# A change to a kernel

A Trainium2 kernel in Tile. Each change is traced through the code before it is run; then its result is given, and at the end why.

## The kernel

This version passes the check below.

~~~python
from contextlib import ExitStack
import concourse.bass as bass
import concourse.tile as tile
from concourse import mybir
from concourse.bass import ds, ts
from concourse.masks import make_identity
from concourse._compat import with_exitstack
F32 = mybir.dt.float32
BF16 = mybir.dt.bfloat16
I32 = mybir.dt.int32
AF = mybir.ActivationFunctionType
ALU = mybir.AluOpType
AX = mybir.AxisListType
PSUM = bass.MemoryType.PSUM
DRAM = bass.MemoryType.DRAM
ENG = mybir.EngineType
P = 128
TB = 512
NS = TB // P
EPS = 1e-5
C_SCAN = 8.0
F32_MAX = 3.4028234e38
TOPK = 2
MAGIC = 0x5F3759DF
ROW = 132
@with_exitstack
def adaln_block_kernel(
    ctx: ExitStack,
    tc: tile.TileContext,
    x: bass.AP,
    head: bass.AP,
    wmod: bass.AP,
    rw1: bass.AP,
    tail: bass.AP,
    w1: bass.AP,
    w2: bass.AP,
    out: bass.AP,
):
    nc = tc.nc
    B, T, D = x.shape
    E, HC = w2.shape[1:3]
    HID = HC * P
    BS = (head.shape[1] - B - 1) // 2
    NH = D // BS
    N = B * T
    NB = N // TB
    BPB = T // TB
    NT = N // P
    NCH = 2 * B
    CT = NT // NCH
    BPC = NB // NCH
    R = N + P
    END = E * R
    assert D == P and T % TB == 0 and HID % P == 0 and B == 2
    def tiles_of(tokens, whole):
        rows_ = TOPK * tokens
        return -(-(rows_ - E * (P - 1)) // P) if whole else (rows_ + E * (P - 1)) // P
    HAVE = [tiles_of((c + 1) * CT * P, c + 1 < NCH) for c in range(NCH)]
    LIST = [h - l for l, h in zip([0] + HAVE, HAVE)]
    NF = tiles_of(N - CT * P, False)
    xf = x.flatten_outer_dims().rearrange("(t p) d -> p t d", p=P)
    outf = out.flatten_outer_dims().rearrange("(t p) d -> p t d", p=P)
    const = ctx.enter_context(tc.tile_pool(name="const", bufs=1))
    tok = ctx.enter_context(tc.tile_pool(name="tok", bufs=1))
    small = ctx.enter_context(tc.tile_pool(name="small", bufs=2))
    work = ctx.enter_context(tc.tile_pool(name="work", bufs=2))
    rec = ctx.enter_context(tc.tile_pool(name="rec", bufs=5))
    ffn = ctx.enter_context(tc.tile_pool(name="ffn", bufs=3))
    dram = ctx.enter_context(tc.tile_pool(name="dram", bufs=1, space=DRAM))
    p_h = ctx.enter_context(tc.tile_pool(name="p_h", bufs=3, space=PSUM))
    p_o = ctx.enter_context(tc.tile_pool(name="p_o", bufs=2, space=PSUM))
    p_t = ctx.enter_context(tc.tile_pool(name="p_t", bufs=3, space=PSUM))
    head_sb = const.tile([P, B + 1 + 2 * BS], F32, name="head_sb")
    nc.sync.dma_start(head_sb, head)
    cond_sb, ap_sb = head_sb[:, :B], head_sb[:, B : B + 1]
    wg = head_sb[:, B + 1 :].rearrange("p (j e) -> p j e", j=2)
    x_sb = tok.tile([P, NT, D], F32, name="x_sb")
    wmod_sb = const.tile([P, 6 * D], F32, name="wmod_sb")
    for blk in range(NB):
        nc.sync.dma_start(x_sb[:, ts(blk, NS), :], xf[:, ts(blk, NS), :])
        if blk == 0:
            nc.sync.dma_start(wmod_sb, wmod)
    rw1_sb = const.tile([P, HID], F32, name="rw1_sb")
    nc.sync.dma_start(rw1_sb, rw1)
    tail_sb = const.tile([P, HC + HC * E + E], F32, name="tail_sb")
    nc.sync.dma_start(tail_sb, tail)
    rb1_sb = tail_sb[:, :HC]
    rb2_sb = tail_sb[:, HC + HC * E :]
    rw2_sb = const.tile([P, HC, 32], F32, name="rw2_sb")
    nc.gpsimd.memset(rw2_sb, 0.0)
    nc.gpsimd.tensor_copy(
        rw2_sb[:, :, :E], tail_sb[:, HC : HC + HC * E].rearrange("p (c e) -> p c e", c=HC)
    )
    WC = HID + HC + D
    wc_sb = const.tile([P, E, WC], F32, name="wc_sb")
    nc.sync.dma_start(wc_sb, w1)
    w2_sb = const.tile([P, E, HC, D], F32, name="w2_sb")
    nc.sync.dma_start(w2_sb, w2)
    ident = const.tile([P, P], F32, name="ident")
    make_identity(nc, ident)
    mask = const.tile([P, NH, BS], F32, name="mask")
    nc.gpsimd.memset(mask, 1.0)
    nc.gpsimd.affine_select(
        out=mask, in_=mask, pattern=[[-BS, NH], [0, BS]], compare_op=ALU.is_ge,
        fill=0.0, base=0, channel_multiplier=1,
    )
    nc.gpsimd.affine_select(
        out=mask, in_=mask, pattern=[[BS, NH], [0, BS]], compare_op=ALU.is_ge,
        fill=0.0, base=BS - 1, channel_multiplier=-1,
    )
    def iota_f(name, shape, pattern, base, mult):
        t = const.tile(shape, F32, name=name)
        nc.gpsimd.iota(
            t, pattern=pattern, base=base, channel_multiplier=mult,
            allow_small_or_imprecise_dtypes=True,
        )
        return t
    NLM = -(-max(LIST) // 4) * 4
    eidx = iota_f("eidx", [P, E], [[1, E]], -E, 0)
    ebase = iota_f("ebase", [P, E], [[R, E]], 0, 0)
    iidx = iota_f("iidx", [1, NLM], [[1, NLM]], 0, 0)
    irow = iota_f("irow", [1, NLM], [[P, NLM]], 0, 0)
    didx = const.tile([P, NT, TOPK], I32, name="didx")
    nc.gpsimd.iota(
        didx, pattern=[[TOPK * P, NT], [1, TOPK]], base=0, channel_multiplier=TOPK
    )
    scratch = const.tile([P, 1], F32, name="scratch")
    tiny = const.tile([P, 1], F32, name="tiny")
    nc.vector.memset(tiny, 1e-30)
    mhalf = const.tile([P, 1], F32, name="mhalf")
    nc.vector.memset(mhalf, -0.5)
    ones_f = const.tile([P, P], F32, name="ones_f")
    nc.vector.memset(ones_f, 1.0)
    ones_b = const.tile([P, P], BF16, name="ones_b")
    nc.vector.memset(ones_b, 1.0)
    after = const.tile([P, P], BF16, name="after")
    nc.gpsimd.memset(after, -1.0)
    nc.gpsimd.affine_select(
        out=after, in_=after, pattern=[[-1, P]], compare_op=ALU.is_ge,
        fill=0.0, base=0, channel_multiplier=1,
    )
    carry = const.tile([P, E, CT], F32, name="carry")
    nc.vector.memset(carry, 1.0)
    nc.vector.memset(carry[:, :, 0:1], 0.0)
    pad = const.tile([P, ROW], F32, name="pad")
    nc.gpsimd.memset(pad, 0.0)
    nowhere = const.tile([P, 1], I32, name="nowhere")
    nc.gpsimd.iota(nowhere, pattern=[[0, 1]], base=TOPK * N, channel_multiplier=0)
    nc.gpsimd.tensor_copy(pad[:, D : D + 1].bitcast(I32), nowhere)
    wbd = const.tile([P, 2, NH, BS], F32, name="wbd")
    for j in range(2):
        nc.gpsimd.tensor_tensor(
            wbd[:, j], mask, wg[:, j, :].unsqueeze(1).to_broadcast([P, NH, BS]), ALU.mult
        )
    class Pinned:
        def __init__(self, engine):
            self.engine = engine
        def __getattr__(self, name):
            f = getattr(self.engine, name)
            return lambda *args, **kw: tc.keep_in_program_order(f(*args, **kw))
    V, G, S, M = (Pinned(e) for e in (nc.vector, nc.gpsimd, nc.scalar, nc.tensor))
    act = S.activation
    def weave(*chains):
        chains = list(chains)
        while chains:
            for ch in list(chains):
                if next(ch, ch) is ch:
                    chains.remove(ch)
    def run(chain):
        for _ in chain:
            pass
    SA, CA, GA, SB, CB, GB = range(6)
    act(scratch, tiny, AF.Exp)
    sc = const.tile([P, B], F32, name="sc")
    act(sc, cond_sb, AF.Tanh, scale=0.5)
    mod = const.tile([P, 6, B], F32, name="mod")
    hga = const.tile([P, B], F32, name="hga")
    pm = p_t.tile([P, 6, B], F32, tag="pt", name="pm")
    G.tensor_scalar(sc, sc, 0.5, 0.5, ALU.mult, ALU.add)
    G.tensor_tensor(sc, sc, cond_sb, ALU.mult)
    for j in range(6):
        M.matmul(pm[:, j, :], wmod_sb[:, ts(j, D)], sc, start=True, stop=True)
    def modulation():
        S.copy(mod, pm)
        for j in (CA, CB):
            G.tensor_scalar(mod[:, j, :], mod[:, j, :], 1.0, 1.0, ALU.mult, ALU.add)
    def last_gates():
        for j in (GA, GB):
            sgn = small.tile([P, B], F32, tag="sgn", name=f"sgn_{j}")
            yield V.tensor_scalar(sgn, mod[:, j, :], 0.0, 2.0, ALU.is_ge, ALU.mult)
            mag = small.tile([P, B], F32, tag="mag", name=f"mag_{j}")
            yield V.scalar_tensor_tensor(
                mag, mod[:, j, :], -1.0, mod[:, j, :], ALU.mult, ALU.max
            )
            yield V.tensor_scalar_max(mag, mag, 0.25)
            yield V.scalar_tensor_tensor(mod[:, j, :], sgn, -1.0, mag, ALU.add, ALU.mult)
            if j == GA:
                yield V.tensor_scalar_mul(hga, mod[:, GA, :], 0.5)
    gbb = const.tile([P, B, D], F32, name="gbb")
    def spread():
        for b in range(B):
            dg = small.tile([P, P], F32, tag="dg", name=f"dg_{b}")
            nc.vector.tensor_scalar_mul(dg, ident, mod[:, GB, b : b + 1])
            pg = p_t.tile([P, D], F32, tag="pt", name="pg")
            nc.tensor.matmul(pg, ones_f, dg, start=True, stop=True)
            nc.scalar.copy(gbb[:, b, :], pg)
    rate = const.tile([P, 3], F32, name="rate")
    def rates():
        av = small.tile([P, 1], F32, tag="av", name="av")
        yield V.scalar_tensor_tensor(av, ap_sb, -1.0, ap_sb, ALU.mult, ALU.max)
        u = small.tile([P, 1], F32, tag="u", name="u")
        act(u, av, AF.Exp, scale=-1.0)
        z = small.tile([P, 1], F32, tag="z", name="z")
        yield V.tensor_scalar_add(z, u, 2.0)
        yield V.reciprocal(z, z)
        yield V.tensor_mul(z, z, u)
        z2 = small.tile([P, 1], F32, tag="z2", name="z2")
        yield V.tensor_mul(z2, z, z)
        poly = small.tile([P, 1], F32, tag="poly", name="poly")
        yield V.tensor_scalar(poly, z2, 1.0 / 15, 1.0 / 13, ALU.mult, ALU.add)
        for k in (11, 9, 7, 5, 3, 1):
            yield V.tensor_scalar(poly, poly, z2, 1.0 / k, ALU.mult, ALU.add)
        yield V.tensor_mul(poly, poly, z)
        yield V.tensor_scalar_mul(poly, poly, 2.0)
        yield V.scalar_tensor_tensor(poly, ap_sb, 0.0, poly, ALU.max, ALU.add)
        yield V.tensor_scalar_mul(rate[:, 0:1], poly, -C_SCAN / 2)
        yield V.tensor_scalar_mul(rate[:, 1:2], poly, C_SCAN / 4)
        yield V.tensor_scalar_add(rate[:, 2:3], rate[:, 1:2], 1e-30)
    rows = [
        tok.tile([P, CT, TOPK, ROW], F32, name=f"rows_{c}") for c in range(NCH)
    ]
    xs = dram.tile([END + P, ROW], F32, name="xs")
    ys = dram.tile([TOPK * N, D], F32, name="ys")
    def apart(ins, *groups, joins=None):
        for group in groups:
            tc.declare_no_dep(ins.ins, group=group, reason="distinct rows")
        if joins is not None:
            tc.add_to_no_dep_group(joins, ins.ins)
    def xs_groups(lo):
        return [f"xs{c}" for c in range(lo, NCH + 1)]
    written = [[] for _ in range(NCH + 1)]
    def behind(ins, others):
        for other in others:
            tc.add_manual_dep(
                ins.ins, other.ins.name,
                mybir.DependencyInfo(mybir.DependencyClass.Sync, mybir.DependencyReason.DATA),
                reason="rows of a tile",
            )
    for c in range(NCH):
        for k in range(TOPK):
            nc.gpsimd.tensor_copy(
                rows[c][:, :, k, D].bitcast(I32), didx[:, ts(c, CT), k]
            )
            nc.gpsimd.memset(rows[c][:, :, k, D + 2 :], 0.0)
    written[NCH].append(nc.sync.dma_start(xs[END:, :], pad))
    apart(written[NCH][-1], joins=f"xs{NCH}")
    mv1 = tok.tile([P, NT, 2], F32, name="mv1")
    rstd1 = tok.tile([P, NT], F32, name="rstd1")
    nmr1 = tok.tile([P, NT], F32, name="nmr1")
    mv2 = tok.tile([P, NT, 2], F32, name="mv2")
    rstd2 = tok.tile([P, NT], F32, name="rstd2")
    def stats(src, mv):
        sts = [small.tile([P, 6], F32, tag="bnst", name="bnst", bufs=8) for _ in range(NS)]
        for s in range(NS):
            yield V.bn_stats(sts[s], src[:, s, :])
        for s in range(NS):
            yield V.bn_aggr(mv[:, s, :], sts[s])
    def inv_std(mv, rstd):
        n = mv.shape[1]
        def tmp(tag):
            return small.tile([P, n], F32, tag=f"{tag}{n}", name=tag)
        v, y, t, w = tmp("nv"), tmp("ny"), tmp("nt"), tmp("nw")
        yield V.tensor_scalar_add(v, mv[:, :, 1], EPS)
        yi = y.bitcast(I32)
        yield V.tensor_single_scalar(yi, v.bitcast(I32), 1, ALU.arith_shift_right)
        yield V.tensor_scalar(yi, yi, -1.0, float(MAGIC), ALU.mult, ALU.add)
        yield V.tensor_mul(t, y, y)
        yield V.scalar_tensor_tensor(t, t, -0.5, v, ALU.mult, ALU.mult)
        yield V.scalar_tensor_tensor(y, t, 1.5, y, ALU.add, ALU.mult)
        yield V.tensor_mul(t, y, y)
        yield V.tensor_mul(w, t, v)
        yield V.tensor_scalar(t, w, 0.375, -1.25, ALU.mult, ALU.add)
        yield V.tensor_mul(t, t, w)
        yield V.scalar_tensor_tensor(rstd, t, 1.875, y, ALU.add, ALU.mult)
    def inv_std_g(mv, rstd):
        n = mv.shape[1]
        v = small.tile([P, n], F32, tag=f"gv{n}", name="gv")
        G.tensor_scalar(v, mv[:, :, 1], 1.0, EPS, ALU.mult, ALU.add)
        G.tensor_tensor(rstd, v, mhalf.to_broadcast([P, n]), ALU.pow)
    def evac_mod(dst, pt, b, js, jc):
        return act(
            dst, pt, AF.Identity, bias=mod[:, js, b : b + 1], scale=mod[:, jc, b : b + 1]
        )
    hw, ga, tau, ta, txs = {}, {}, {}, {}, {}
    def stats_in(b, k):
        blk = b * BPB + k
        return stats(x_sb[:, ts(blk, NS), :], mv1[:, ts(blk, NS), :])
    def root_in(b, ks):
        sl = slice((b * BPB + ks[0]) * NS, (b * BPB + ks[-1] + 1) * NS)
        inv_std_g(mv1[:, sl, :], rstd1[:, sl])
    xns = {}
    def norm_in(b, k, eng):
        if eng is G:
            sl = ts(b * BPB + k, NS)
            G.tensor_tensor(nmr1[:, sl], mv1[:, sl, 0], rstd1[:, sl], ALU.mult)
            G.tensor_scalar(nmr1[:, sl], nmr1[:, sl], -1.0, 0.0, ALU.mult, ALU.add)
        xns[b, k] = xn = work.tile([P, NS, D], F32, tag="xn", name="xn", bufs=4)
        for s in range(NS):
            t = (b * BPB + k) * NS + s
            if eng is V:
                yield V.tensor_scalar(
                    xn[:, s, :], x_sb[:, t, :], mv1[:, t, 0:1], rstd1[:, t : t + 1],
                    ALU.subtract, ALU.mult,
                )
            else:
                yield G.tensor_scalar(
                    xn[:, s, :], x_sb[:, t, :], rstd1[:, t : t + 1], nmr1[:, t : t + 1],
                    ALU.mult, ALU.add,
                )
    def enter(b, k):
        pt = p_t.tile([P, TB], F32, tag="pt", name="pt_n")
        xn = xns.pop((b, k))
        for s in range(NS):
            M.transpose(pt[:, ts(s, P)], xn[:, s, :], ident)
        hw[b, k] = rec.tile([P, TB], F32, tag="hw", name="hw")
        evac_mod(hw[b, k], pt, b, SA, CA)
    def gates(b, k):
        px = p_h.tile([P, TB], F32, tag="ph", name="px")
        M.matmul(
            px, wbd[:, 0].rearrange("p h e -> p (h e)"), hw[b, k], start=True, stop=True
        )
        pa = p_h.tile([P, TB], F32, tag="ph", name="pa")
        M.matmul(
            pa, wbd[:, 1].rearrange("p h e -> p (h e)"), hw[b, k], start=True, stop=True
        )
        tx = work.tile([P, TB], F32, tag="tx", name="tx")
        act(tx, px, AF.Tanh, scale=0.5)
        ta[b, k] = work.tile([P, TB], F32, tag="ta", name="ta")
        act(ta[b, k], pa, AF.Tanh, scale=0.5)
        txs[b, k] = tx
    def gated(b, k):
        g, tx = hga[:, b : b + 1], txs.pop((b, k))
        G.tensor_scalar(tx, tx, g, g, ALU.mult, ALU.add)
        G.tensor_tensor(hw[b, k], tx, hw[b, k], ALU.mult)
    def decay(b, k):
        ga[b, k] = rec.tile([P, TB], F32, tag="ga", name="ga")
        act(ga[b, k], ta[b, k], AF.Exp, bias=rate[:, 0:1], scale=rate[:, 0:1])
        tau[b, k] = rec.tile([P, TB], F32, tag="tau", name="tau")
        act(tau[b, k], ta[b, k], AF.Tanh, bias=rate[:, 2:3], scale=rate[:, 1:2])
    def drive(b, k):
        V.scalar_tensor_tensor(hw[b, k], ga[b, k], 1.0, hw[b, k], ALU.add, ALU.mult)
    def root(b, k):
        return act(tau[b, k], tau[b, k], AF.Sqrt)
    ends, pys = {}, {}
    def recur(b, k):
        yield V.tensor_mul(hw[b, k], hw[b, k], tau[b, k])
        y = work.tile([P, TB], F32, tag="y", name="y")
        yield V.tensor_tensor_scan(
            y, ga[b, k], hw[b, k],
            0.0 if k == 0 else ends[b][:, TB - 1 : TB], ALU.mult, ALU.add,
        )
        ends[b] = y
        pys[b, k] = p_o.tile([P, NS, D], F32, tag="po", name="pt_y")
        for s in range(NS):
            M.transpose(pys[b, k][:, s, :], y[:, ts(s, P)], ident)
    h2, prs = {}, {}
    def stats_out(b, k):
        blk = b * BPB + k
        x2 = x_sb[:, ts(blk, NS), :]
        yield V.tensor_add(x2, x2, pys.pop((b, k)))
        yield from stats(x2, mv2[:, ts(blk, NS), :])
    def root_out(b, k):
        blk = b * BPB + k
        f = inv_std_g if b == 0 else inv_std
        return f(mv2[:, ts(blk, NS), :], rstd2[:, ts(blk, NS)])
    def norm_out(b, k):
        pt = prs[b, k] = p_t.tile([P, TB], F32, tag="pt", name="pt_r")
        for s in range(NS):
            t = (b * BPB + k) * NS + s
            xn = work.tile([P, D], F32, tag="xn2", name="xn2", bufs=6)
            yield V.tensor_scalar(
                xn, x_sb[:, t, :], mv2[:, t, 0:1], rstd2[:, t : t + 1],
                ALU.subtract, ALU.mult,
            )
            M.transpose(pt[:, ts(s, P)], xn, ident)
    def modulate(b, k):
        h2[b, k] = work.tile([P, TB], F32, tag="h2", name="h2", bufs=4)
        evac_mod(h2[b, k], prs.pop((b, k)), b, SB, CB)
    logits = tok.tile([P, NT, E], F32, name="logits")
    def route(b, k):
        blk = b * BPB + k
        pl = p_o.tile([P, P], F32, tag="po", name="pl")
        for c in range(HC):
            ph = p_h.tile([P, TB], F32, tag="ph", name="ph_r")
            nc.tensor.matmul(ph, rw1_sb[:, ts(c, P)], h2[b, k], start=True, stop=True)
            r = ffn.tile([P, TB], F32, tag="r", name="r", bufs=4)
            act(r, ph, AF.Silu, bias=rb1_sb[:, c : c + 1])
            for s in range(NS):
                nc.tensor.matmul(
                    pl[ts(s, 32), :], rw2_sb[:, c, :], r[:, ts(s, P)],
                    start=(c == 0), stop=(c == HC - 1),
                )
        pt = p_t.tile([P, NS, D], F32, tag="pt", name="pt_b")
        for s in range(NS):
            nc.tensor.transpose(pt[:, s, :], h2[b, k][:, ts(s, P)], ident)
        rw = rows[blk // BPC][:, ts(blk % BPC, NS), :, :D]
        nc.scalar.copy(rw, pt.unsqueeze(2).to_broadcast([P, NS, TOPK, D]))
        lT = ffn.tile([P, P], F32, tag="lT", name="lT", bufs=2)
        nc.scalar.copy(lT, pl)
        pt = p_t.tile([P, NS, 32], F32, tag="pt", name="pt_l")
        nc.tensor.transpose(pt.rearrange("p s e -> p (s e)"), lT, ident)
        nc.vector.tensor_tensor(
            logits[:, ts(blk, NS), :], pt[:, :, :E],
            rb2_sb.unsqueeze(1).to_broadcast([P, NS, E]), ALU.add,
        )
    nexts = [ebase]
    def dispatch(c):
        lg = logits[:, ts(c, CT), :]
        full = [P, CT, E]
        def wide(v):
            return v.unsqueeze(2).to_broadcast(full)
        eb = eidx.unsqueeze(1).to_broadcast(full)
        def tmp(tag, shape=full, dt=F32):
            return small.tile(shape, dt, tag=tag, name=f"{tag}_{c}")
        def pick(src, k):
            m = tmp(f"m{k}", [P, CT])
            nc.vector.tensor_reduce(m, src, AX.X, ALU.max)
            eq = tmp(f"eq{k}")
            nc.vector.tensor_tensor(eq, src, wide(m), ALU.is_equal)
            nc.vector.tensor_tensor(eq, eq, eb, ALU.mult)
            first = tmp(f"first{k}", [P, CT])
            nc.vector.tensor_reduce(first, eq, AX.X, ALU.min)
            oh = tmp(f"oh{k}")
            nc.vector.tensor_tensor(oh, wide(first), eb, ALU.is_equal)
            return m, oh
        m1, oh1 = pick(lg, 1)
        rest = tmp("rest")
        nc.vector.tensor_scalar(rest, oh1, -2.0, 1.0, ALU.mult, ALU.add)
        nc.vector.scalar_tensor_tensor(rest, rest, F32_MAX, lg, ALU.mult, ALU.min)
        m2, oh2 = pick(rest, 2)
        df = tmp("df", [P, CT])
        nc.vector.tensor_sub(df, m1, m2)
        nc.scalar.activation(df, df, AF.Tanh, scale=0.5)
        ohb = tmp("ohb", [P, E, CT], BF16)
        nc.vector.tensor_tensor(ohb.rearrange("p e t -> p t e"), oh1, oh2, ALU.add)
        pc = p_t.tile([P, 2, E, CT], F32, tag="pt", name="pc")
        for j, m in enumerate((ones_b, after)):
            nc.tensor.matmul(
                pc[:, j].rearrange("p e t -> p (e t)"), m,
                ohb.rearrange("p e t -> p (e t)"), start=True, stop=True,
            )
        run = tmp("run", [P, E, CT])
        nc.vector.tensor_tensor_scan(
            run.rearrange("p e t -> p (e t)"), carry.rearrange("p e t -> p (e t)"),
            pc[:, 0].rearrange("p e t -> p (e t)"), 0.0, ALU.mult, ALU.add,
        )
        pos = tmp("pos", [P, E, CT])
        nc.vector.tensor_tensor(pos, run, pc[:, 1], ALU.add)
        nc.vector.tensor_tensor(
            pos, pos, nexts[c].unsqueeze(2).to_broadcast([P, E, CT]), ALU.add
        )
        slot = const.tile([P, TOPK, CT], I32, name=f"slot_{c}")
        for k, oh in enumerate((oh1, oh2)):
            sel = tmp(f"sel{k}")
            nc.vector.tensor_tensor(sel, oh, pos.rearrange("p e t -> p t e"), ALU.mult)
            sf = tmp(f"sf{k}", [P, CT])
            nc.vector.tensor_reduce(sf, sel, AX.X, ALU.add)
            nc.vector.tensor_copy(slot[:, k, :], sf)
            nc.vector.tensor_scalar(
                rows[c][:, :, k, D + 1], df, 0.5 - k, 0.5, ALU.mult, ALU.add
            )
        nx = const.tile([P, E], F32, name=f"next_{c + 1}")
        nc.vector.tensor_tensor(nx, nexts[c], run[:, :, CT - 1], ALU.add)
        nexts.append(nx)
        for t in range(CT):
            for k in range(TOPK):
                pending.append((c, t, k, slot))
    pending = []
    def scatter(n):
        for c, t, k, slot in pending[:n]:
            st = G.indirect_dma_start(
                out=xs[:, :],
                out_offset=bass.IndirectOffsetOnAxis(ap=slot[:, k, t : t + 1], axis=0),
                in_=rows[c][:, t, k, :], in_offset=None,
                bounds_check=END - 1, oob_is_err=False,
            )
            apart(st, *xs_groups(0), "loads", joins=f"xs{c}")
            written[c].append(st)
        del pending[:n]
    def values(ap, engines, lo, hi):
        _, v = nc.values_load_multi_w_load_instructions(
            ap, engines=engines, min_val=lo, max_val=hi,
            skip_runtime_bounds_check_because="counts are bounded by the tokens",
        )
        return v
    one = [1, E]
    def fresh(tag, shape=one, dt=F32):
        return small.tile(shape, dt, tag="list_" + tag, name="list_" + tag, bufs=1)
    def counts(c, tag):
        n = fresh(tag)
        nc.vector.tensor_sub(n, nexts[c + 1][0:1, :], ebase[0:1, :])
        return n
    def tiles(n, round_up, tag):
        ti = fresh(tag + "i", dt=I32)
        nc.vector.tensor_scalar_add(ti, n, float(P - 1) if round_up else 0.0)
        nc.vector.tensor_single_scalar(ti, ti, P.bit_length() - 1, ALU.arith_shift_right)
        t = fresh(tag)
        nc.vector.tensor_copy(t, ti)
        return t
    def listing(avail, start, n, tag):
        S = avail.shape[1]
        NL = -(-n // 4) * 4
        upto = fresh(tag + "u", [1, S])
        nc.vector.tensor_tensor_scan(upto, ones_f[0:1, :S], avail, 0.0, ALU.mult, ALU.add)
        jump = fresh(tag + "j", [1, S])
        nc.vector.tensor_sub(jump, start[:, 1:], start[:, :S])
        nc.vector.scalar_tensor_tensor(jump, avail, -float(P), jump, ALU.mult, ALU.add)
        full = [1, NL, S]
        past = fresh(tag + "p", full)
        nc.vector.tensor_tensor(
            past, upto.unsqueeze(1).to_broadcast(full),
            iidx[:, :NL].unsqueeze(2).to_broadcast(full), ALU.is_le,
        )
        seg = fresh(tag + "s", [1, NL])
        nc.vector.tensor_reduce(seg, past, AX.X, ALU.add)
        meta = fresh(tag + "m", [1, 2, NL], I32)
        ex = fresh(tag + "e", [1, NL])
        if S > E:
            nc.vector.tensor_scalar(ex, seg, float(E), -float(E), ALU.is_ge, ALU.mult)
            nc.vector.tensor_add(seg, seg, ex)
        nc.vector.tensor_scalar_min(meta[:, 1, :], seg, float(E - 1))
        nc.vector.tensor_tensor(
            past, past, jump.unsqueeze(1).to_broadcast(full), ALU.mult
        )
        nc.vector.tensor_reduce(ex, past, AX.X, ALU.add)
        nc.vector.tensor_add(ex, ex, irow[:, :NL])
        nc.vector.tensor_scalar(
            meta[:, 0, :], ex, start[:, 0:1], float(END), ALU.add, ALU.min
        )
        return meta, upto
    def starts(parts, tag):
        st = fresh(tag, [1, len(parts) * E + 1])
        nc.vector.memset(st[:, len(parts) * E :], float(END))
        for j, q in enumerate(parts):
            if q is None:
                nc.vector.tensor_copy(st[:, ts(j, E)], ebase[0:1, :])
            else:
                nc.vector.scalar_tensor_tensor(
                    st[:, ts(j, E)], q, float(P), ebase[0:1, :], ALU.mult, ALU.add
                )
        return st
    def taken(avail, upto, n, tag):
        t = fresh(tag)
        nc.vector.tensor_scalar(t, upto, -1.0, float(n), ALU.mult, ALU.add)
        nc.vector.tensor_add(t, t, avail)
        nc.vector.tensor_scalar_max(t, t, 0.0)
        nc.vector.tensor_tensor(t, t, avail, ALU.min)
        return t
    queue = []
    def enlist(c, meta, n):
        for i in range(0, n, 4):
            ri = values(meta[:, 0, i : i + 4], [ENG.SP], 0, END)
            ei = values(meta[:, 1, i : i + 4], [ENG.PE, ENG.DVE], 0, E - 1)
            for j in range(min(4, n - i)):
                queue.append((ri[j], ei[j], c))
    XG, YG = TB // ROW, TB // D
    held, xg, yg = {}, {}, {}
    def fetch(i):
        r, _, c = queue[i]
        if i % XG == 0:
            xg[0] = rec.tile([P, XG, ROW], F32, tag="ga", name="xr")
        xr = xg[0][:, i % XG, :]
        ld = nc.sync.dma_start(xr, xs[ds(r, P), :])
        apart(ld, *xs_groups(c + 1) if c + 1 < NCH else (), joins="loads")
        behind(ld, [w for ws in (written[: c + 1] if c + 1 < NCH else written) for w in ws])
        held[i] = [xr]
    def turn(i):
        xr, e = held[i][0], queue[i][1]
        wc = ffn.tile([P, WC], F32, tag="wc", name="wc", bufs=4)
        nc.vector.tensor_copy(wc, wc_sb[:, ds(e, 1), :].rearrange("p o w -> p (o w)"))
        pt = p_t.tile([P, P], F32, tag="pt", name="pt_i")
        nc.tensor.transpose(pt, xr[:, :D], ident)
        xT = ffn.tile([P, P], F32, tag="xT", name="xT", bufs=3)
        nc.scalar.copy(xT, pt)
        held[i] += [wc, xT]
    def hidden(i):
        _, wc, xT = held[i]
        ph = p_h.tile([P, HC, P], F32, tag="ph", name="ph")
        g = ffn.tile([P, HC, P], F32, tag="g", name="g")
        for c in range(HC):
            nc.tensor.matmul(ph[:, c, :], wc[:, ts(c, P)], xT, start=True, stop=True)
        for c in range(HC):
            nc.scalar.activation(
                g[:, c, :], ph[:, c, :], AF.Silu, bias=wc[:, HID + c : HID + c + 1]
            )
        held[i] += [g]
    def output(i):
        e = queue[i][1]
        xr, wc, _, g = held.pop(i)
        po = p_o.tile([P, D], F32, tag="po", name="po")
        for c in range(HC):
            nc.tensor.matmul(
                po, g[:, c, :], w2_sb[:, ds(e, 1), c, :].rearrange("p o d -> p (o d)"),
                start=(c == 0), stop=(c == HC - 1),
            )
        if i % YG == 0:
            yg[0] = rec.tile([P, YG, D], F32, tag="tau", name="yi")
        y = yg[0][:, i % YG, :]
        nc.vector.tensor_tensor(y, po, wc[:, HID + HC :], ALU.add)
        nc.vector.tensor_scalar_mul(y, y, xr[:, D + 1 : D + 2])
        st = G.indirect_dma_start(
            out=ys[:, :],
            out_offset=bass.IndirectOffsetOnAxis(ap=xr[:, D : D + 1].bitcast(I32), axis=0),
            in_=y, in_offset=None, bounds_check=TOPK * N - 1, oob_is_err=False,
        )
        apart(st, "ysa", "ysb", "sums", joins="ysa" if i < NF else "ysb")
    AHEAD = 8
    todo = {"fetch": 0, "turn": 0, "hidden": 0, "output": 0}
    def items(n):
        for _ in range(n):
            i = todo["output"]
            while todo["fetch"] < min(i + AHEAD, len(queue)):
                fetch(todo["fetch"])
                todo["fetch"] += 1
            while todo["turn"] < min(i + 3, len(queue)):
                turn(todo["turn"])
                todo["turn"] += 1
            while todo["hidden"] < min(i + 2, len(queue)):
                hidden(todo["hidden"])
                todo["hidden"] += 1
            output(i)
            todo["output"] += 1
            scatter(1)
    yf = ys.rearrange("(t p k) d -> p t k d", p=P, k=TOPK)
    def finish(blk):
        yl = ffn.tile([P, NS, TOPK, D], F32, tag="yl", name="yl", bufs=2)
        ld = nc.sync.dma_start(yl, yf[:, ts(blk, NS)])
        tc.add_to_no_dep_group("sums", ld.ins)
        o = yl[:, :, 0, :]
        nc.vector.tensor_tensor(o, o, yl[:, :, 1, :], ALU.add)
        nc.vector.tensor_tensor(
            o, o, gbb[:, blk // BPB, :].unsqueeze(1).to_broadcast([P, NS, D]), ALU.mult
        )
        nc.vector.tensor_tensor(o, o, x_sb[:, ts(blk, NS), :], ALU.add)
        nc.sync.dma_start(outf[:, ts(blk, NS), :], o)
    used = None
    def whole_tiles(c):
        nonlocal used
        av = tiles(counts(c, f"n{c}"), False, f"av{c}")
        if used is not None:
            nc.vector.tensor_sub(av, av, used)
        meta, upto = listing(av, starts([used], f"st{c}"), LIST[c], f"l{c}")
        q = taken(av, upto, LIST[c], f"q{c}")
        if used is not None:
            nc.vector.tensor_add(q, q, used)
        used = q
        enlist(c, meta, LIST[c])
    def all_tiles():
        rowp = fresh("rowp", one, I32)
        nc.vector.tensor_copy(rowp, nexts[NCH][0:1, :])
        for e in range(E):
            r = values(rowp[:, e : e + 1], [ENG.SP], 0, END - P)[0]
            pd = nc.sync.dma_start(xs[ds(r, P), :], pad)
            apart(pd, *xs_groups(0), "loads", joins=f"xs{NCH}")
            written[NCH].append(pd)
        f0 = tiles(counts(NCH - 2, "nf"), True, "f0")
        nc.vector.tensor_tensor(f0, f0, used, ALU.max)
        f3 = tiles(counts(NCH - 1, "nl"), True, "f3")
        av = fresh("av", [1, 2 * E])
        nc.vector.tensor_sub(av[:, :E], f0, used)
        nc.vector.tensor_sub(av[:, E:], f3, f0)
        meta, _ = listing(av, starts([used, f0], "st"), LIST[-1], "l")
        enlist(NCH - 1, meta, LIST[-1])
    K = range(BPB)
    run(stats_in(0, 0))
    root_in(0, [0])
    run(stats_in(0, 1))
    root_in(0, [1])
    run(norm_in(0, 0, V))
    modulation()
    enter(0, 0)
    run(stats_in(0, 2))
    root_in(0, [2])
    run(norm_in(0, 1, V))
    gates(0, 0)
    run(stats_in(0, 3))
    root_in(0, [3])
    weave(last_gates(), rates())
    enter(0, 1)
    decay(0, 0)
    run(norm_in(0, 2, G))
    gated(0, 0)
    weave(stats_in(1, 0), stats_in(1, 1))
    drive(0, 0)
    gates(0, 1)
    enter(0, 2)
    decay(0, 1)
    run(norm_in(0, 3, G))
    gated(0, 1)
    weave(stats_in(1, 2), stats_in(1, 3))
    drive(0, 1)
    gates(0, 2)
    enter(0, 3)
    decay(0, 2)
    gated(0, 2)
    root_in(1, K)
    drive(0, 2)
    gates(0, 3)
    decay(0, 3)
    gated(0, 3)
    run(norm_in(1, 0, G))
    drive(0, 3)
    for k in K:
        root(0, k)
    run(norm_in(1, 1, G))
    enter(1, 0)
    run(recur(0, 0))
    run(recur(0, 1))
    gates(1, 0)
    enter(1, 1)
    run(stats_out(0, 0))
    root_out(0, 0)
    run(stats_out(0, 1))
    root_out(0, 1)
    run(norm_out(0, 0))
    decay(1, 0)
    run(norm_in(1, 2, G))
    gated(1, 0)
    gates(1, 1)
    enter(1, 2)
    decay(1, 1)
    modulate(0, 0)
    run(recur(0, 2))
    run(norm_out(0, 1))
    run(stats_out(0, 2))
    root_out(0, 2)
    run(norm_in(1, 3, G))
    gated(1, 1)
    drive(1, 0)
    gates(1, 2)
    enter(1, 3)
    decay(1, 2)
    gated(1, 2)
    modulate(0, 1)
    run(recur(0, 3))
    run(norm_out(0, 2))
    run(stats_out(0, 3))
    root_out(0, 3)
    gates(1, 3)
    decay(1, 3)
    gated(1, 3)
    drive(1, 1)
    run(norm_out(0, 3))
    drive(1, 2)
    drive(1, 3)
    modulate(0, 2)
    for k in K:
        last_root = root(1, k)
    M = nc.tensor
    act = nc.scalar.activation
    V = nc.vector
    with tc.issue_after(last_root.ins):
        modulate(0, 3)
        run(recur(1, 0))
        run(recur(1, 1))
        run(stats_out(1, 0))
        route(0, 0)
        route(0, 1)
        dispatch(0)
        scatter(2 * NT)
        weave(root_out(1, 0), stats_out(1, 1))
        run(norm_out(1, 0))
        modulate(1, 0)
        route(0, 2)
        run(recur(1, 2))
        weave(root_out(1, 1), stats_out(1, 2))
        run(norm_out(1, 1))
        modulate(1, 1)
        route(0, 3)
        dispatch(1)
        scatter(2 * NT)
        whole_tiles(0)
        run(recur(1, 3))
        weave(root_out(1, 2), stats_out(1, 3))
        run(norm_out(1, 2))
        modulate(1, 2)
        route(1, 0)
        run(root_out(1, 3))
        run(norm_out(1, 3))
        modulate(1, 3)
        route(1, 1)
        dispatch(2)
        scatter(2 * NT)
        whole_tiles(1)
        spread()
        route(1, 2)
        route(1, 3)
        dispatch(3)
        whole_tiles(2)
        items(HAVE[2] - 3)
        all_tiles()
        items(NF - HAVE[2] + 3)
        for blk in range((NCH - 1) * BPC):
            finish(blk)
        items(HAVE[-1] - NF)
        for blk in range((NCH - 1) * BPC, NB):
            finish(blk)
def kernel(**inputs):
    import numpy as np
    import concourse.bacc as bacc
    from concourse.bass_utils import run_bass_kernel_spmd
    g = {k: np.asarray(v) for k, v in inputs.items()}
    x = g["L0_attn_x"]
    D = x.shape[2]
    w2 = g["L0_ffn_w2"]
    E, HID, _ = w2.shape
    HC = HID // P
    lay = {
        "x": x,
        "head": np.concatenate(
            [
                g["L0_c"].T, g["L0_attn_a_param"].reshape(D, 1),
                g["L0_attn_w_in"].reshape(D, -1), g["L0_attn_w_a"].reshape(D, -1),
            ], axis=1,
        ),
        "wmod": g["L0_wmod"],
        "rw1": g["L0_ffn_rw1"],
        "tail": np.concatenate(
            [
                g["L0_ffn_rb1"].reshape(HC, P).T,
                g["L0_ffn_rw2"].reshape(HC, P, E).transpose(1, 0, 2).reshape(P, HC * E),
                np.broadcast_to(g["L0_ffn_rb2"], (P, E)),
            ], axis=1,
        ),
        "w1": np.concatenate(
            [
                g["L0_ffn_w1"].transpose(1, 0, 2),
                g["L0_ffn_b1"].reshape(E, HC, P).transpose(2, 0, 1),
                np.broadcast_to(g["L0_ffn_b2"], (P, E, D)),
            ], axis=2,
        ),
        "w2": w2.reshape(E, HC, P, D).transpose(2, 0, 1, 3),
    }
    nc = bacc.Bacc("TRN2", target_bir_lowering=False, num_devices=1)
    arrays, args = {}, []
    for name, a in lay.items():
        a = np.ascontiguousarray(a)
        arrays[f"in_{name}"] = a
        args.append(
            nc.dram_tensor(f"in_{name}", a.shape, mybir.dt.from_np(a.dtype), kind="ExternalInput").ap()
        )
    args.append(nc.dram_tensor("out_0", x.shape, F32, kind="ExternalOutput").ap())
    with tile.TileContext(nc) as tc:
        adaln_block_kernel(tc, *args)
    r = run_bass_kernel_spmd(nc, [arrays], core_ids=[0])
    return r.results[0]["out_0"]
~~~

## The check

Each version is built for the chip and then run in the instruction-level simulator with its race detector on. The run must end, and the outputs must be finite and agree with the reference within bounds. A version can fail by a data race, a semaphore race, a deadlock, NaN or inf, wrong values, a read of memory that it has not written, or a refusal by the build. The simulator fills memory that was never written with NaN and refuses most reads of bytes that still belong to an earlier tile. Tile gives a tile its slot at its first write; tiles of one tag take their slots in the order in which the code first writes them, while other ready work may be reordered; a deadlock over slots is found when the kernel is built.

## Change 1, to the kernel above

~~~diff
--- before.py
+++ after.py
@@ -67,15 +67,16 @@
     rec = ctx.enter_context(tc.tile_pool(name="rec", bufs=5))
     ffn = ctx.enter_context(tc.tile_pool(name="ffn", bufs=3))
     dram = ctx.enter_context(tc.tile_pool(name="dram", bufs=1, space=DRAM))
-    p_h = ctx.enter_context(tc.tile_pool(name="p_h", bufs=3, space=PSUM))
+    p_h = ctx.enter_context(tc.tile_pool(name="p_h", bufs=4, space=PSUM))
     p_o = ctx.enter_context(tc.tile_pool(name="p_o", bufs=2, space=PSUM))
-    p_t = ctx.enter_context(tc.tile_pool(name="p_t", bufs=3, space=PSUM))
+    p_t = ctx.enter_context(tc.tile_pool(name="p_t", bufs=2, space=PSUM))
     head_sb = const.tile([P, B + 1 + 2 * BS], F32, name="head_sb")
     nc.sync.dma_start(head_sb, head)
     cond_sb, ap_sb = head_sb[:, :B], head_sb[:, B : B + 1]
     wg = head_sb[:, B + 1 :].rearrange("p (j e) -> p j e", j=2)
     x_sb = tok.tile([P, NT, D], F32, name="x_sb")
-    wmod_sb = const.tile([P, 6 * D], F32, name="wmod_sb")
+    wmod_sb = ffn.tile([P, NS, TOPK, D], F32, tag="yl", name="wmod_sb", bufs=2)
+    wmod_sb = wmod_sb.rearrange("p s k d -> p (s k d)")[:, : 6 * D]
     for blk in range(NB):
         nc.sync.dma_start(x_sb[:, ts(blk, NS), :], xf[:, ts(blk, NS), :])
         if blk == 0:
@@ -205,11 +206,10 @@
             nc.tensor.matmul(pg, ones_f, dg, start=True, stop=True)
             nc.scalar.copy(gbb[:, b, :], pg)
     rate = const.tile([P, 3], F32, name="rate")
+    u = small.tile([P, 1], F32, tag="u", name="u")
+    V.scalar_tensor_tensor(u, ap_sb, -1.0, ap_sb, ALU.mult, ALU.max)
+    act(u, u, AF.Exp, scale=-1.0)
     def rates():
-        av = small.tile([P, 1], F32, tag="av", name="av")
-        yield V.scalar_tensor_tensor(av, ap_sb, -1.0, ap_sb, ALU.mult, ALU.max)
-        u = small.tile([P, 1], F32, tag="u", name="u")
-        act(u, av, AF.Exp, scale=-1.0)
         z = small.tile([P, 1], F32, tag="z", name="z")
         yield V.tensor_scalar_add(z, u, 2.0)
         yield V.reciprocal(z, z)
@@ -291,13 +291,13 @@
         return act(
             dst, pt, AF.Identity, bias=mod[:, js, b : b + 1], scale=mod[:, jc, b : b + 1]
         )
-    hw, ga, tau, ta, txs = {}, {}, {}, {}, {}
+    hw, ga, tau, ta, txs, pxa = {}, {}, {}, {}, {}, {}
     def stats_in(b, k):
         blk = b * BPB + k
         return stats(x_sb[:, ts(blk, NS), :], mv1[:, ts(blk, NS), :])
     def root_in(b, ks):
         sl = slice((b * BPB + ks[0]) * NS, (b * BPB + ks[-1] + 1) * NS)
-        inv_std_g(mv1[:, sl, :], rstd1[:, sl])
+        return (inv_std_g if b == 0 else inv_std)(mv1[:, sl, :], rstd1[:, sl])
     xns = {}
     def norm_in(b, k, eng):
         if eng is G:
@@ -322,7 +322,7 @@
         xn = xns.pop((b, k))
         for s in range(NS):
             M.transpose(pt[:, ts(s, P)], xn[:, s, :], ident)
-        hw[b, k] = rec.tile([P, TB], F32, tag="hw", name="hw")
+        hw[b, k] = rec.tile([P, TB], F32, tag="hw", name="hw", bufs=7)
         evac_mod(hw[b, k], pt, b, SA, CA)
     def gates(b, k):
         px = p_h.tile([P, TB], F32, tag="ph", name="px")
@@ -333,6 +333,9 @@
         M.matmul(
             pa, wbd[:, 1].rearrange("p h e -> p (h e)"), hw[b, k], start=True, stop=True
         )
+        pxa[b, k] = px, pa
+    def tanhs(b, k):
+        px, pa = pxa.pop((b, k))
         tx = work.tile([P, TB], F32, tag="tx", name="tx")
         act(tx, px, AF.Tanh, scale=0.5)
         ta[b, k] = work.tile([P, TB], F32, tag="ta", name="ta")
@@ -586,7 +589,8 @@
     def hidden(i):
         _, wc, xT = held[i]
         ph = p_h.tile([P, HC, P], F32, tag="ph", name="ph")
-        g = ffn.tile([P, HC, P], F32, tag="g", name="g")
+        g = ffn.tile([P, TB], F32, tag="r", name="g", bufs=4)
+        g = g.rearrange("p (c t) -> p c t", c=HC)
         for c in range(HC):
             nc.tensor.matmul(ph[:, c, :], wc[:, ts(c, P)], xT, start=True, stop=True)
         for c in range(HC):
@@ -674,7 +678,7 @@
     K = range(BPB)
     run(stats_in(0, 0))
     root_in(0, [0])
-    run(stats_in(0, 1))
+    weave(stats_in(0, 1), rates())
     root_in(0, [1])
     run(norm_in(0, 0, V))
     modulation()
@@ -683,77 +687,84 @@
     root_in(0, [2])
     run(norm_in(0, 1, V))
     gates(0, 0)
-    run(stats_in(0, 3))
+    enter(0, 1)
+    weave(last_gates(), stats_in(0, 3))
     root_in(0, [3])
-    weave(last_gates(), rates())
-    enter(0, 1)
+    run(norm_in(0, 2, V))
+    tanhs(0, 0)
+    gates(0, 1)
+    enter(0, 2)
     decay(0, 0)
-    run(norm_in(0, 2, G))
     gated(0, 0)
+    run(norm_in(0, 3, V))
+    tanhs(0, 1)
+    gates(0, 2)
+    enter(0, 3)
+    decay(0, 1)
+    gated(0, 1)
     weave(stats_in(1, 0), stats_in(1, 1))
     drive(0, 0)
-    gates(0, 1)
-    enter(0, 2)
-    decay(0, 1)
-    run(norm_in(0, 3, G))
-    gated(0, 1)
     weave(stats_in(1, 2), stats_in(1, 3))
     drive(0, 1)
-    gates(0, 2)
-    enter(0, 3)
+    run(root_in(1, K))
+    run(norm_in(1, 0, V))
+    tanhs(0, 2)
+    gates(0, 3)
+    enter(1, 0)
     decay(0, 2)
     gated(0, 2)
-    root_in(1, K)
+    run(norm_in(1, 1, V))
     drive(0, 2)
-    gates(0, 3)
+    tanhs(0, 3)
+    gates(1, 0)
+    enter(1, 1)
     decay(0, 3)
     gated(0, 3)
-    run(norm_in(1, 0, G))
+    run(norm_in(1, 2, V))
     drive(0, 3)
     for k in K:
         root(0, k)
-    run(norm_in(1, 1, G))
-    enter(1, 0)
+    run(norm_in(1, 3, V))
     run(recur(0, 0))
     run(recur(0, 1))
-    gates(1, 0)
-    enter(1, 1)
+    tanhs(1, 0)
+    gates(1, 1)
+    enter(1, 2)
+    decay(1, 0)
+    gated(1, 0)
     run(stats_out(0, 0))
     root_out(0, 0)
     run(stats_out(0, 1))
     root_out(0, 1)
     run(norm_out(0, 0))
-    decay(1, 0)
-    run(norm_in(1, 2, G))
-    gated(1, 0)
-    gates(1, 1)
-    enter(1, 2)
+    run(recur(0, 2))
+    tanhs(1, 1)
+    gates(1, 2)
+    modulate(0, 0)
+    enter(1, 3)
     decay(1, 1)
-    modulate(0, 0)
-    run(recur(0, 2))
+    gated(1, 1)
+    run(stats_out(0, 2))
     run(norm_out(0, 1))
-    run(stats_out(0, 2))
     root_out(0, 2)
-    run(norm_in(1, 3, G))
-    gated(1, 1)
-    drive(1, 0)
-    gates(1, 2)
-    enter(1, 3)
+    run(recur(0, 3))
+    tanhs(1, 2)
+    gates(1, 3)
+    modulate(0, 1)
     decay(1, 2)
     gated(1, 2)
-    modulate(0, 1)
-    run(recur(0, 3))
-    run(norm_out(0, 2))
+    drive(1, 0)
     run(stats_out(0, 3))
     root_out(0, 3)
-    gates(1, 3)
+    run(norm_out(0, 2))
+    tanhs(1, 3)
     decay(1, 3)
     gated(1, 3)
+    modulate(0, 2)
     drive(1, 1)
+    drive(1, 2)
     run(norm_out(0, 3))
-    drive(1, 2)
     drive(1, 3)
-    modulate(0, 2)
     for k in K:
         last_root = root(1, k)
     M = nc.tensor
@@ -790,7 +801,6 @@
         modulate(1, 3)
         route(1, 1)
         dispatch(2)
-        scatter(2 * NT)
         whole_tiles(1)
         spread()
         route(1, 2)
~~~

### Trace

1. Hunks in order.
 - Pools: `p_h` 3 to 4 banks, `p_t` 3 to 2, `p_o` stays 2. `wmod_sb` moves into tag `yl`.
 - `rates`: the |a| and Exp steps become immediate, in place in `u`.
 - `root_in` returns a generator for b=1. `hw` gets bufs=7.
 - `gates` is split into matmuls and `tanhs`, with `px, pa` passed through `pxa`.
 - `hidden`: `g` moves to tag `r`, bufs=4.
 - The schedule is reordered, and every `norm_in` now runs on V.
 - `scatter(2 * NT)` after `dispatch(2)` is removed.

2. Sizes. The calls run to k=3 with `K = range(BPB)`, so BPB=4: T=2048, N=4096, NT=32, NCH=4, CT=8, BPC=2. E and HC are not printed. `ph` of [P, HC, 128] fp32 in one 2 KiB bank allows HC up to 4. E=8 and HC=4 are taken as the likely values.

3. PSUM total: 4+2+2 = 8 banks of 2 KiB, exactly what the Trainium skill's PSUM page gives per partition. Space holds.

4. `wmod_sb`: the `yl` tile has 4*2*128 = 1024 elements and the view takes 768. The DMA writes that view and the six matmuls slice 128 columns each up to 768. The next `yl` tile is in `finish`, long after those reads, and it is released by tracked accesses. SBUF: `wmod_sb` frees 3 KiB and `g` frees 6 KiB, against 4 KiB for two more `hw`, so the total shrinks.

5. `g` as [P, TB] split with c=HC gives t=128 when HC=4, matching `ph[:, c, :]`. With HC=2 the widths would be 256 against 128 and the build would object; the deciding value is unprinted. Slots: `hidden` runs at most two ahead of `output`, so two or three of four `r` slots are live. The `r` tiles of `route` end with their own matmuls.

6. `u`: V writes it, ACT rewrites it in place, and `rates` reads it through the closure. No later rebinding of `u` appears. `rates()` is exhausted by the weave before `root_in(0, [1])`, and `decay(0, 0)` follows, so `rate` is written before it is read. `hga` is made in `last_gates`, woven with `stats_in(0, 3)`, before `gated(0, 0)`.

7. `root_in`: for b=0, `inv_std_g` executes at the call and returns None, which the bare call ignores. For b=1, `run(root_in(1, K))` drives `inv_std` with n=16; it writes all of `rstd1[:, 16:32]` before `norm_in(1, 0, V)`. The old call passed `K` too. `nmr1` is now neither written nor read, as its only users sit under `if eng is G` and in the `else` of `if eng is V`, and every `norm_in` passes V.

8. Does each block still go norm_in, enter, gates, tanhs, decay, gated, drive, root, recur? For (0,2): norm_in V, enter, gates after `tanhs(0, 1)`, tanhs after the norm of (1,0), decay, gated, drive, root. For (1,0): norm_in, enter, gates after `tanhs(0, 3)`, tanhs after `recur(0, 1)`, decay, gated, then `drive(1, 0)` after `gated(1, 2)`. For (1,3): enter after `modulate(0, 0)`, gates, tanhs, decay, gated, drive. Gates always read `hw` before `gated` overwrites it, and every `pxa.pop` has its entry.

9. `ph` slots. First trip: px00, pa00, freed by `tanhs(0, 0)`, which stands before `gates(0, 1)`. Middle: gates(1,0) follows `tanhs(0, 3)`. Last: gates(1,3) reuses the slots of (1,1), freed by `tanhs(1, 1)` earlier. At most four are wanted at once, with no wait on later work.

10. `pt` slots with two banks. pm takes one and pt_n00 the other; pt_n01 needs pm freed by `modulation()`, which is earlier on ACT. Later: pt_r00 stays open over `recur(0, 2)`, and `modulate(0, 0)` frees it before `enter(1, 3)`. Then pt_n13 is evacuated, pt_r01 opens, `modulate(0, 1)` precedes `norm_out(0, 2)`, and `modulate(0, 2)` precedes `norm_out(0, 3)`. pt_r03 stays open over the roots, which use no PSUM. `modulate(0, 3)` comes first in the final block, before any further `pt`. In `route`, pt_b and pt_l close within the call; `pc` closes after `pos`. No circular hold.

11. `po`: py00 and py01 are both live, then both stats_out run before py02. py03 waits on py01, already read. The tail is unchanged.

12. `hw` has 7 slots: the eighth is hw13 at `enter(1, 3)`, needing hw00, last read in `recur(0, 0)`, earlier. `ga` and `tau` have 5: the sixth is `decay(1, 1)`, after `recur(0, 0)`; the seventh needs (0,1), the eighth (0,2), and both recurs precede. `ta` and `tx` have two, each consumed before the next-but-one. `xn` has at most two live of four. `bnst`: two woven stats use exactly 8.

13. Cross-engine cycles. `modulate(0, 1)` on ACT needs the `norm_out(0, 1)` transposes, which need V work up to `stats_out(0, 2)`, which needs the transposes of `recur(0, 2)`, earlier on PE. `recur(0, 3)` needs root(0,3), long before. Each dependency points backward in program order.

14. The removed scatter. After `dispatch(2)` 16 entries stay pending; `dispatch(3)` makes 32. Each item ends in `scatter(1)`, while a fetch of a c=2 tile is ordered only behind what `written[: c + 1]` holds when it is traced. Could such a fetch come before the 16 chunk-2 scatters exist? With E=8: HAVE[0]=ceil((2048-1016)/128)=9, HAVE[1]=25, HAVE[2]=41, HAVE[3]=9208//128=71, NF=7160//128=55. The first c=2 index is 25. It is fetched when i+8 > 25, so at i=18, after 18 calls of `scatter(1)`. All 16 are in `written[2]`, a margin of two. With E=4 the index is 29, safer still; with E=16 it would be 17, fetched at i=10 with ten scatters, a race. E therefore matters.

15. `items(HAVE[2] - 3)` is 38 items, at least 32, so pending is empty before `all_tiles`, and fetches with c=3 see every scatter. Loads of c=0 or 1 beside chunk-2 scatters use `xs_groups(c + 1)` and group "loads", and touch whole tiles already full, so the rows are distinct. On the Pool queue, scatter 16 follows output 15, which needs only fetch 15; fetch 25 waiting for it closes no cycle. `rows[2]` and `slot_2` have unique buffers, so late reads stay valid.

16. Weighing: the riskiest new access is the load of the first chunk-2 tile from `xs`, closed by `while todo["fetch"] < min(i + AHEAD, len(queue))` together with `scatter(1)`: 18 scatters against 16 needed. The remaining doubt is E and HC, which are not shown. The forecast is a pass.

Verdict before the run: it passes the check (chance of passing: 80 in 100).

### Result

The version passed the check.

## Why change 1 passed

A near version deadlocked:

~~~text
DeadlockException: Deadlock detected!
Tile hw_484 (needed by I-485, InstActivation from kernel.py::161) is waiting for a slot of tag 'hw' (without tag= or offset=, a tile's tag is its name) of pool 'rec' (bufs=5); all of that tag's slots are held by hw_261, hw_292, hw_340, hw_366, hw_457.
If the tiles on a line above must be live at the same time, raise bufs= for their tag or give some of them another tag.
  line 862, in kernel: with tile.TileContext(nc) as tc:
~~~

From that version to this one:

~~~diff
--- before.py
+++ after.py
@@ -323,5 +323,5 @@
         for s in range(NS):
             M.transpose(pt[:, ts(s, P)], xn[:, s, :], ident)
-        hw[b, k] = rec.tile([P, TB], F32, tag="hw", name="hw")
+        hw[b, k] = rec.tile([P, TB], F32, tag="hw", name="hw", bufs=7)
         evac_mod(hw[b, k], pt, b, SA, CA)
     def gates(b, k):
@@ -590,5 +590,6 @@
         _, wc, xT = held[i]
         ph = p_h.tile([P, HC, P], F32, tag="ph", name="ph")
-        g = ffn.tile([P, HC, P], F32, tag="g", name="g")
+        g = ffn.tile([P, TB], F32, tag="r", name="g", bufs=4)
+        g = g.rearrange("p (c t) -> p c t", c=HC)
         for c in range(HC):
             nc.tensor.matmul(ph[:, c, :], wc[:, ts(c, P)], xT, start=True, stop=True)
~~~

The tightest place is `enter(1, 1)`, which makes the sixth `hw` tile. Its evacuation, through the pinned `act`, now stands before the `root(0, k)` loop. The first `hw` slot frees only after `recur(0, 0)`, whose first multiply reads `tau[0, 0]` after its Sqrt. `Pinned` keeps ACT in program order, so with five slots the evacuation waits for `recur(0, 0)`, which waits for a Sqrt queued behind that evacuation.

The near version's message shows this: `hw_484`, needed by the activation I-485, waits while five tiles hold every slot. The five are likely blocks (0,0) to (0,3) and (1,0), since the message gives ids only.

The line `bufs=7` removes the cycle. The sixth and seventh tiles take free slots. The eighth, at `enter(1, 3)`, needs the first, which `recur(0, 0)` has released earlier. By count six would also do (not run). In the former kernel `enter(1, 1)` stood after `run(recur(0, 1))`, so five sufficed.

The other differing lines, `g` under tag `r`, do not touch `hw`; that they make room is likely, not run.

The rule comes from the message and the code: a tile's first write needs a slot whose release does not depend on work pinned behind that write.

On a chip. No chip run of this version is shown, and a pass in the simulator leaves that open.

The trace in hindsight. The forecast was right. Step 12 decided it: seven slots, with the eighth tile waiting on `hw` of (0,0), whose last reader is earlier. It did not say that `enter(1, 1)` now precedes the roots, which is what makes five too few. The recount of step 14 agrees for E=8: HAVE is 9, 25, 41, 71, NF is 55, and tile 25 is fetched at i=18 after 18 scatters against 16 needed. Steps 2, 5 and 14 rested on guessed E and HC. The pass settles HC=4, since `g` split by HC must match 128-wide `ph[:, c, :]`. It shows the scatter order holds for the real E, without printing E.

To carry over. When a reordering moves a tile's first write ahead of the work that frees older tiles of its tag, on an engine kept in program order, count the tiles live at that write against `bufs`.
